# A change to a kernel

A Trainium2 kernel in raw Bass. Each change is traced through the code before it is run; then its result is given, and at the end why.

## The inputs

From the reference program:

~~~python
kernel_name = 'mk_gnn_preln_d4_gnn_r64_570b59'
~~~

The reference program's inputs, by name, type and shape:

~~~text
x: float32 [100000, 64]
src: int32 [25000]
dst: int32 [25000]
edge_attr_32: float32 [25000, 32]
L0_gnn_W_msg_w: float32 [64, 160]
L0_gnn_W_msg_b: float32 [64]
L0_gnn_W_w: float32 [128, 160]
L0_gnn_W_b: float32 [128]
L0_gnn_a: float32 [128, 1]
L1_gnn_fc_w: float32 [64, 64]
L1_gnn_fc_b: float32 [64]
L2_gnn_W1: float32 [64, 64]
L2_gnn_b1: float32 [64]
L2_gnn_W2: float32 [64, 64]
L2_gnn_b2: float32 [64]
L3_gnn_W1: float32 [64, 64]
L3_gnn_b1: float32 [64]
L3_gnn_W2: float32 [64, 64]
L3_gnn_b2: float32 [64]
~~~

## The kernel

This version passes the check below. Parts that the changes do not touch are left out, as marked.

~~~python
from contextlib import ExitStack
import concourse.bass as bass
from concourse import mybir
from concourse.alu_op_type import AluOpType as ALU
F32 = mybir.dt.float32
F16 = mybir.dt.float16
I32 = mybir.dt.int32
ACT = mybir.ActivationFunctionType
P = 128
N = 100000
E = 25000
F = 64
EF = 32
TILES = -(-E // P)
EPAD = TILES * P
GT = 4
GROUPS = TILES // GT
W = GT * P
# ... lines 19 to 21 left out
HALF = TILES // 2
# ... lines 23 to 28 left out
class Step:
    def __init__(self, h, off):
        self.h, self.off = h, off
    def at(self, c=0):
        return self.h * UNROLL + (self.off + c)
    def back(self, lag):
        return Step(self.h, self.off - lag)
    def ring(self, r):
        return self.off % r
    def turn(self, r):
        return self.h * (UNROLL // r) + self.off // r
def need(eng, sem, value, cap=None):
    if isinstance(value, int):
        if value <= 0:
            return
        if cap is not None:
            value = min(value, cap)
    eng.wait_ge(sem, value)
def pool_need(eng, s, sem, value):
# ... lines 48 to 50 left out
    eng.sem_inc(s["passed"], 1)
def pipeline(eng, n, parts):
    most = max(lag for lag, _ in parts)
    def slot(h, off, check):
        for lag, fn in parts:
            if not check or 0 <= off - lag < n:
                fn(Step(h, off - lag))
    head = -(-(most + UNROLL + 1) // UNROLL) * UNROLL
    tail = n // UNROLL * UNROLL
    for t in range(head):
        slot(0, t, True)
    with eng.Fori(head // UNROLL, tail // UNROLL) as h:
        for j in range(UNROLL):
            slot(h, j, False)
    for t in range(tail, n + most):
        slot(0, t, True)
def build(nc, A, out):
    with ExitStack() as top:
        def sb(name, shape, dt=F32, ctx=top):
            return ctx.enter_context(nc.sbuf_tensor(name, shape, dt))
        def dram(name, shape, dt=F32):
            return nc.dram_tensor(name, shape, dt).ap()
        bank = [top.enter_context(nc.psum_tensor(f"bank{i}", [P, 512], F32)) for i in range(8)]
        C = dict(
            ident=sb("ident", [P, P]), center=sb("center", [P, P]), mean=sb("mean", [P, P]),
# ... lines 76 to 78 left out
            take_sum=sb("take_sum", [P, F]),
            src=sb("src_i", [P, TILES], I32), dst=sb("dst_i", [P, TILES], I32),
            scat=sb("scat_i", [P, TILES], I32), slot=sb("slot_i", [P, TILES], I32),
            slotf=sb("slot_f", [P, TILES]), oscale=sb("oscale", [P, TILES]))
# ... lines 83 to 91 stand in the diff
            res=[dram(f"res{i}", (F, EPAD)) for i in range(3)],
            own=[dram(f"self{i}", (F, EPAD)) for i in range(4)],
            h3=dram("h3_cols", (F, EPAD)))
        K = dict(nc=nc, A=A, out=out, bank=bank, C=C, D=D, sb=sb)
        with ExitStack() as ctx:
            hist = index_phase(K, ctx)
            table_phase(K, ctx, hist)
# ... lines 99 to 103 left out
        for stage in "BCDEF":
            edge_phase(K, stage)
def sems(nc, ctx, prefix, names):
    def made(name, keys):
        return {k: one(f"{prefix}_{name}{k}", ctx, nc) for k in keys}
    out = {}
    for name, _, ring in (n.partition(":") for n in names.split()):
        if ring == "n":
            out[name] = made(name, (1, 2, 3))
        elif ring:
            out[name] = made(name, range(int(ring)))
        else:
            out[name] = one(f"{prefix}_{name}", ctx, nc)
    return out
def one(name, ctx, nc):
    sem = nc.alloc_semaphore(name)
    ctx.phase_sems.append(sem)
    return sem
class Phase:
    def __init__(self, nc):
        self.nc, self.buffers, self.phase_sems = nc, ExitStack(), []
    def enter_context(self, buffer):
        return self.buffers.enter_context(buffer)
# ... lines 127 to 133 left out
def index_phase(K, outer):
    nc, A, C, D, bank = K["nc"], K["A"], K["C"], K["D"], K["bank"]
# ... lines 136 to 140 left out
    with Phase(nc) as ctx:
        def sb(name, shape, dt=F32):
            return ctx.enter_context(nc.sbuf_tensor(name, shape, dt))
# ... lines 144 to 164 left out
        s = sems(nc, ctx, "ix", "cleared loaded weights pool v pe evac rows")
        mark = {}
        with nc.Block() as block:
            NW = 9 + 8 + 10
            @block.vector
            def _(v):
# ... lines 171 to 189 left out
                link(v.tensor_tensor(C["center"][:, :], C["center"][:, :], C["ident"][:, :], ALU.add))
# ... lines 191 to 196 left out
                v.wait_ge(s["loaded"], 9 * 16)
                link(v.tensor_copy(ef[:, :, :], ed[:, :, :]))
                same, last = q[:, 0, :], q[:, 1, :]
# ... lines 200 to 246 left out
            def _(g):
                g.memset(C["ident"][:, :], 0.0).then_inc(s["pool"], 1)
                g.wait_ge(s["pool"], 1)
                g.affine_select(out=C["ident"][:, :], in_=C["ident"][:, :], compare_op=ALU.not_equal, fill=1.0,
                                base=0, pattern=[[-1, P]], channel_multiplier=1).then_inc(s["pool"], 1)
                g.iota(io[:, :], pattern=[[1, LO]], base=0, channel_multiplier=0).then_inc(s["pool"], 1)
                g.iota(tn[:, :], pattern=[[P, TILES]], base=P, channel_multiplier=0).then_inc(s["pool"], 1)
                g.iota(pn[:, :], pattern=[[0, 1]], base=0, channel_multiplier=1).then_inc(s["pool"], 1)
            @block.sync
            def _(sp):
                def load(dst_ap, src_ap, sem=s["weights"]):
                    sp.dma_start(dst_ap, src_ap).then_inc(sem, 16)
                sp.wait_ge(s["cleared"], 1)
                full = (HALF - 1) * 256
# ... lines 261 to 278 left out
                for tile_, name in ((wm, "L0_gnn_W_msg_w"), (ww, "L0_gnn_W_w")):
                    load(tile_[:, 0:F], A[name][:, 0:F])
                    load(tile_[:, F:96], A[name][:, 2 * F:160])
                    load(tile_[:, 96:160], A[name][:, F:2 * F])
                load(wb[:, :], A["L0_gnn_W_b"].rearrange("(f o) -> f o", o=1))
                load(a_col[:, :], A["L0_gnn_a"])
                load(fcw[:, :], A["L1_gnn_fc_w"])
                load(C["fc"][F:F + 1, :], A["L1_gnn_fc_b"].rearrange("(o f) -> o f", o=1), s["rows"])
# ... lines 287 to 295 stand in the diff
                pe.matmul(bank[0][0:1, 0:HALF], q[:, 4, 255:256], C["ident"][0:HALF, 0:HALF], start=True, stop=True)
                pe.matmul(bank[0][0:1, 128:128 + HALF], q[:, 3, 255:256], C["ident"][0:HALF, 0:HALF],
                          start=True, stop=True).then_inc(s["pe"], 1)
# ... lines 299 to 301 left out
                for i, a in enumerate((ef[:, 0, :], ef[:, 1, :], q[:, 2, :], q[:, 1, :])):
                    for j in range(2):
                        last = pe.transpose(bank[2 + i][:, 128 * j:128 * j + HALF], a[:, 128 * j:128 * j + P],
                                            C["ident"][0:HALF, 0:HALF])
                last.then_inc(s["pe"], 1)
                pe.wait_ge(s["v"], mark["a"])
                pe.wait_ge(s["weights"], NW * 16)
# ... lines 309 to 321 left out
def table_phase(K, outer, H):
    nc, A, C, D, bank = K["nc"], K["A"], K["C"], K["D"], K["bank"]
    with Phase(nc) as ctx:
        def sb(name, shape, dt=F32):
            return ctx.enter_context(nc.sbuf_tensor(name, shape, dt))
# ... lines 327 to 336 left out
        ring = sb("x_ring", [P, 2, GT * F])
        idx_ring = sb("x_idx_ring", [P, 2, GT], I32)
        s = sems(nc, ctx, "tb", "hot counted v rooted stored indexed gathered:2 kept:2 passed")
        with nc.Block() as block:
# ... lines 341 to 375 left out
            def _(pe):
                def count(g):
                    k = g.ring(R)
                    first = isinstance(g.at(), int) and g.at() == 0
                    final = isinstance(g.at(), int) and g.at() == TILES - 1
                    pe.wait_ge(s["hot"], g.at(1))
                    for m in range(2):
# ... lines 383 to 387 left out
                        last = pe.matmul(bank[2 + m][0:HALF, :], d_h2[:, k, part], d_lo[:, k, :], start=False,
# ... lines 389 to 395 left out
            def _(sp):
                def keep(g):
# ... lines 398 to 412 left out
def unit_phase(K, kind):
    nc, A, C, D, bank = K["nc"], K["A"], K["C"], K["D"], K["bank"]
# ... lines 415 to 418 left out
    with Phase(nc) as ctx:
        def sb(name, r, shape=W, dt=F32):
            return ctx.enter_context(nc.sbuf_tensor(f"{kind}_{name}", [P, r, shape], dt))
        x_in, xT, h1, x2, h2, res = sb("x_in", 4), sb("xT", 2), sb("h1", 2), sb("x2", 4), sb("h2", 2), sb("res", 2)
        act2, x3, h3, act3, y, x4, rows = (sb("act2", 2), sb("x3", 4), sb("h3", 2), sb("act3", 2), sb("y", 1),
                                           sb("x4", 2), sb("rows", 2))
        square, std, rstd = (sb(a, 3) for a in ("square", "std", "rstd"))
# ... lines 426 to 452 left out
        with nc.Block() as block:
            @block.sync
            def _(sp):
                def load(g):
# ... lines 457 to 460 left out
                def keep(i):
# ... lines 462 to 482 left out
                parts = [(0, load)] + [keep(i) for i in range(len(kept))]
# ... lines 484 to 498 left out
            def _(pe):
                def turn(g):
                    pe.wait_ge(s["loaded"][g.ring(4)], g.turn(4) * 16 + 16)
                    need(pe, s["xT"], g.at(), n)
                    for j in range(GT):
                        last = pe.transpose(bank[0][:, j * P:j * P + P], x_in[:, g.ring(4), j * P:j * P + P],
                                            C["ident"][:, :])
                    last.then_inc(s["turned"], 1)
                def center(i, src, ready, r):
# ... lines 508 to 513 left out
                def variance(i):
# ... lines 515 to 538 left out
                def turn_back(g):
                    pe.wait_ge(s["x4"], g.at(1))
                    need(pe, s["out_rows"], g.at())
                    for j in range(GT):
                        last = pe.transpose(bank[7][:, j * P:j * P + P], x4[:, g.ring(2), j * P:j * P + P],
                                            C["ident"][:, :])
                    last.then_inc(s["outT"], 1)
                parts = [variance(1)]
# ... lines 547 to 556 left out
            def _(act_):
# ... lines 558 to 565 left out
                def squares(i):
# ... lines 567 to 578 left out
                def deviation(i):
# ... lines 580 to 585 left out
                def relu(i):
# ... lines 587 to 598 left out
                parts = [log_var(1)]
# ... lines 600 to 607 left out
            def _(v):
                reads = {1: bool(convs), 2: True, 3: node}
                def normalise(i):
                    def part(g):
# ... lines 612 to 618 left out
                        if i == 1 and convs:
# ... lines 620 to 622 left out
                            v.tensor_tensor(x2[:, g.ring(4), :], xT[:, g.ring(2), :], h1[:, g.ring(2), :],
                                            ALU.add).then_inc(s["x2"], 1)
                        if i == 2:
# ... lines 626 to 628 left out
                            v.tensor_tensor(res[:, g.ring(2), :], x2[:, g.ring(4), :], h2[:, g.ring(2), :],
                                            ALU.add).then_inc(s["res"], 1)
                    return NORM_LAG[i], part
                def layer2(g):
                    v.wait_ge(s["conv2"][2], g.at(1))
                    v.wait_ge(s["res"], g.at(1))
# ... lines 635 to 637 left out
                    v.scalar_tensor_tensor(x3[:, g.ring(4), :], bank[6][:, :], C["bias"][:, 1:2],
                                           res[:, g.ring(2), :], ALU.add, ALU.add).then_inc(s["x3"], 1)
                def layer3(g):
# ... lines 641 to 643 left out
                    v.scalar_tensor_tensor(y[:, 0, :], bank[6][:, :], C["bias"][:, 3:4], h3[:, g.ring(2), :],
                                           ALU.add, ALU.add).then_inc(s["y"], 1)
# ... lines 646 to 648 left out
                    v.scalar_tensor_tensor(x4[:, g.ring(2), :], y[:, 0, :], 0.0, x3[:, g.ring(4), :],
                                           ALU.max, ALU.add).then_inc(s["x4"], 1)
                parts = [normalise(1)]
# ... lines 652 to 656 left out
def gather(s, eng, table, rows, idx, ring, idx_ring, per, width, reader, count):
    def fetch(g):
        k = g.ring(2)
        pool_need(eng, s, reader[k], g.turn(2) * count)
        eng.tensor_copy(idx_ring[:, k, 0:per], idx[:, bass.ds(g.at() * per, per)]).then_inc(s["indexed"], 1)
        pool_need(eng, s, s["indexed"], g.at(1))
        for j in range(per):
            eng.indirect_dma_start(
                out=ring[:, k, j * width:(j + 1) * width], out_offset=None, in_=table,
                in_offset=bass.IndirectOffsetOnAxis(ap=idx_ring[:, k, j:j + 1], axis=0),
                bounds_check=rows - 1, oob_is_err=False).then_inc(s["gathered"][k], 16)
    pipeline(eng, TILES // per, [(0, fetch)])
    for k in range(2):
        eng.wait_ge(s["gathered"][k], (TILES // per - k + 1) // 2 * 16 * per)
def look_up(K, s, eng, ring, idx_ring):
    C = K["C"]
    def fetch(g):
        k = g.ring(2)
        pool_need(eng, s, s["copied"], g.at(-1) * 2)
        eng.tensor_copy(idx_ring[:, k, :], C["src"][:, bass.ds(g.at() * GT, GT)]) \
            .then_inc(s["indexed"], 1)
# ... lines 678 to 683 left out
    def copy(g):
# ... lines 685 to 687 left out
        eng.tensor_copy(C["slotf"][:, bass.ds(g.at() * GT, GT)], got[:, :, 0]).then_inc(s["copied"], 1)
        eng.tensor_copy(C["oscale"][:, bass.ds(g.at() * GT, GT)], got[:, :, 1]).then_inc(s["copied"], 1)
    pipeline(eng, GROUPS, [(0, fetch), (1, copy)])
def mask_phase(K):
    nc, C, D, bank = K["nc"], K["C"], K["D"], K["bank"]
    with Phase(nc) as ctx:
        loc = ctx.enter_context(nc.sbuf_tensor("loc", [P, 2, TILES], F32))
        turned = ctx.enter_context(nc.sbuf_tensor("mask_rows", [HALF, 3, 2, P], F32))
        s = sems(nc, ctx, "mk", "made turned copied stored")
        with nc.Block() as block:
            @block.vector
            def _(v):
# ... lines 700 to 702 left out
                v.tensor_tensor(loc[:, 1, :], loc[:, 0, :], C["oscale"][:, :], ALU.mult).then_inc(s["made"], 1)
                v.wait_ge(s["turned"], 1)
                for i in range(3):
                    last = v.tensor_copy(turned[:, i, :, :].rearrange("p j c -> p (j c)"), bank[i][0:HALF, 0:2 * P])
                last.then_inc(s["copied"], 1)
            @block.tensor
            def _(pe):
                pe.wait_ge(s["made"], 2)
                for i, a in enumerate((loc[:, 0, :], loc[:, 1, :], C["oscale"][:, :])):
                    for j in range(2):
                        last = pe.transpose(bank[i][0:HALF, j * P:j * P + P], a[:, j * HALF:(j + 1) * HALF],
                                            C["ident"][:, :])
                last.then_inc(s["turned"], 1)
# ... lines 716 to 722 stand in the diff
def pair_cols(pairs, g):
    return pairs[bass.ds(g.at() * (GT // 2), GT // 2), :, :].rearrange("q (h f) n -> f (q h) n", h=2)
def cols(a, g):
    return a[:, bass.ds(g.at() * W, W)]
def spread(row, g, partitions):
    return row[:, bass.ds(g.at() * W, W)].broadcast_to([partitions, W])
def attention_phase(K):
    nc, A, C, D, bank = K["nc"], K["A"], K["C"], K["D"], K["bank"]
    n = GROUPS
    with Phase(nc) as ctx:
        def sb(name, p, r, w=W):
            return ctx.enter_context(nc.sbuf_tensor(f"at_{name}", [p, r, w], F32))
        feat, xd, hd, same = sb("feat", P, 4), sb("xd", F, 4), sb("hd", F, 4), sb("same", P, 4)
        edge_in = sb("edge_in", P, 4, GT * 64)
        seam, z, logit, peak = sb("seam", P, 2), sb("z", P, 2), sb("logit", P, 2), sb("peak", P, 2, W + 1)
        da, db = sb("da", P, 2), sb("db", P, 2)
# ... lines 739 to 745 stand in the diff
                 "turned rows res_stored:2 rows_stored:2 pe_passed")
        with nc.Block() as block:
            @block.sync
            def _(sp):
                def load(g):
# ... lines 751 to 756 left out
                    def get(dst, src):
                        sp.dma_start(dst, src).then_inc(s["loaded"][k], 16)
# ... lines 759 to 768 left out
                    else:
                        get(e[:, :, 0:EF],
                            A["edge_attr_32"][bass.ds(g.at() * W, W), :].rearrange("(t p) f -> p t f", p=P))
                def load_x(g):
                    k = g.ring(4)
                    need(sp, s["x1"], g.at(-3), n)
                    sp.dma_start(xd[:, k, :].rearrange("p (t c) -> p t c", c=P), pair_cols(D["dst_pairs"][0], g)) \
                        .then_inc(s["loaded_x"][k], 16)
                def keep(g):
# ... lines 778 to 788 stand in the diff
            def loaded(g):
                return g.turn(4) * 64 + (80 if isinstance(g.at(), int) and g.at() == n - 1 else 64)
            @block.gpsimd
# ... lines 792 to 794 left out
            def _(pe):
                def turn_edges(g):
                    k = g.ring(4)
                    pe.wait_ge(s["loaded"][k], loaded(g))
                    need(pe, s["edge_copied"], g.at())
                    pe.sem_inc(s["pe_passed"], 1)
                    for t in range(GT):
                        last = pe.matmul(bank[0][64:P, t * P:t * P + P], edge_in[:, k, t * 64:t * 64 + 64],
                                         C["ident"][:, :], start=True, stop=True)
                    last.then_inc(s["edge_turned"], 1)
                def logits(g):
# ... lines 806 to 810 left out
                    pe.matmul(bank[1][:, :], C["v_d"][:, :], hd[:, k, :], start=False, stop=True).then_inc(s["logits"], 1)
                def mix(g):
                    k = g.ring(2)
                    pe.wait_ge(s["total"], g.at(1))
                    need(pe, s["agg"], g.at())
                    pe.sem_inc(s["pe_passed"], 1)
                    pe.matmul(bank[2][0:F, :], C["wm_se"][:, :], total[0:96, k, :], start=True, stop=True)
                    pe.matmul(bank[3][0:F, :], C["take_sum"][:, :], total[:, k, :], start=True, stop=True)
                    pe.matmul(bank[4][0:F, :], C["wm_d"][:, :], hd[:, g.ring(4), :], start=True, stop=True) \
                        .then_inc(s["mixed"], 1)
                def center(g):
# ... lines 822 to 828 stand in the diff
                    need(pe, s["std"], g.at())
                    pe.sem_inc(s["pe_passed"], 1)
                    pe.matmul(bank[6][0:F, :], C["mean"][0:F, 0:F], square[:, g.ring(2), :], start=True, stop=True) \
                        .then_inc(s["var"], 1)
                def turn(g):
                    pe.wait_ge(s["h1"], g.at(1))
                    need(pe, s["rows"], g.at())
                    pe.sem_inc(s["pe_passed"], 1)
                    for t in range(GT):
# ... lines 838 to 844 stand in the diff
                def copy_edges(g):
                    act.wait_ge(s["edge_turned"], g.at(1))
                    need(act, s["part"], g.at(-3), n)
                    need(act, s["logits"], g.at(-3), n)
                    act.activation(feat[F:P, g.ring(4), :], bank[0][F:P, :], ACT.Copy).then_inc(s["edge_copied"], 1)
                def bias_logits(g):
                    act.wait_ge(s["logits"], g.at(1))
# ... lines 852 to 854 left out
                def weights(g):
# ... lines 856 to 862 left out
                def invert_sum(g):
# ... lines 864 to 868 left out
                    act.activation(inv[:, k, :], lnsum[:, k, :], ACT.Exp, scale=-1.0).then_inc(s["inv"], 1)
                def relu_agg(g):
# ... lines 871 to 873 left out
                    act.activation(relu[:, k, :], agg[:, k, :], ACT.Relu, bias=C["bias"][0:F, 4:5]).then_inc(s["relu"], 1)
                def squares(g):
                    act.wait_ge(s["centered"], g.at(1))
                    need(act, s["var"], g.at(-1), n)
                    act.activation(square[:, g.ring(2), :], bank[5][0:F, :], ACT.Square).then_inc(s["squared"], 1)
                def deviation(g):
                    k = g.ring(2)
                    act.wait_ge(s["var"], g.at(1))
                    act.activation(std[:, k, :], bank[6][0:F, :], ACT.Ln, bias=C["eps"][0:F, 0:1]).then_inc(s["std"], 1)
                    act.wait_ge(s["std"], g.at(1))
                    need(act, s["h1"], g.at(-1), n)
                    act.activation(rstd[:, k, :], std[:, k, :], ACT.Exp, scale=-0.5).then_inc(s["rstd"], 1)
                def copy_rows(g):
# ... lines 887 to 894 stand in the diff
                    k = g.ring(2)
                    v.wait_ge(s["relu"], g.at(1))
# ... lines 897 to 903 stand in the diff
                    need(v, s["total"], g.at(-1), n)
                    v.tensor_tensor(part[:, k, :], feat[:, g.ring(4), :], weight[:, k, :], ALU.mult) \
                        .then_inc(s["part"], 1)
# ... lines 907 to 909 left out
                    need(v, s["total"], g.at())
                    first = isinstance(g.at(), int) and g.at() == 0
                    v.tensor_tensor_scan(total[:, k, :], decay[:, k, :], part[:, k, :],
                                         0.0 if first else total[:, 1 - k, W - 1:W], ALU.mult, ALU.add) \
                        .then_inc(s["total"], 1)
                def maxima(g):
                    k = g.ring(2)
                    first = isinstance(g.at(), int) and g.at() == 0
# ... lines 918 to 927 left out
                    else:
                        v.tensor_copy(peak[:, k, 0:1], peak[:, 1 - k, W:W + 1]).then_inc(s["peak_in"], 1)
# ... lines 930 to 938 left out
                    v.tensor_tensor(da[:, k, :], seam[:, k, :], peak[:, k, 0:W], ALU.add).then_inc(s["da"], 1)
                    v.wait_ge(s["da"], g.at(1))
                    v.tensor_tensor(da[:, k, :], da[:, k, :], peak[:, k, 1:W + 1], ALU.subtract).then_inc(s["dd"], 1)
                def divide(g):
# ... lines 943 to 945 left out
                    v.tensor_tensor(scaled[:, k, :], bank[2][0:F, :], inv[:, k, :], ALU.mult).then_inc(s["scaled"], 1)
                    v.wait_ge(s["scaled"], g.at(1))
                    need(v, s["relu"], g.at(-1), n)
                    v.tensor_tensor(agg[:, k, :], bank[4][0:F, :], scaled[:, k, :], ALU.add).then_inc(s["agg"], 1)
                def normalise(g):
                    k = g.ring(2)
                    v.wait_ge(s["rstd"], g.at(1))
                    need(v, s["turned"], g.at(-1), n)
                    need(v, s["res"], g.at(-1), n)
                    v.scalar_tensor_tensor(h1[:, k, :], bank[5][0:F, :], 0.0, rstd[:, k, :], ALU.max, ALU.mult) \
# ... lines 956 to 968 stand in the diff
    i = "BCDEF".index(stage)
    first, mid, norm, last = stage == "B", stage in "CE", stage in "BD", stage == "F"
    KR = F + 1 if first else F
    weight = C["fc"][:, :] if first else C["wconv"][0:F, i - 1, 0:F]
    bias = None if first else C["bias"][0:F, i - 1:i]
    with Phase(nc) as ctx:
        def sb(name, p, r, w=W, dt=F32):
# ... lines 976 to 993 stand in the diff
        kept = [] if last else [(hs, s["hs"], D["own"][i])]
        if first:
            kept.append((res, s["res"], D["res"][1]))
        if stage == "D":
            kept.append((h, s["h"], D["h3"]))
        def kept_free(eng, g):
            if kept:
                need(eng, s["kept"][g.ring(2)], g.turn(2) * (16 * len(kept)))
        with nc.Block() as block:
            @block.sync
            def _(sp):
                def load(g):
                    k = g.ring(4)
# ... lines 1007 to 1025 stand in the diff
                    if norm:
                        get(base[:, k, :], cols(D["res"][0 if first else 1], g))
# ... lines 1028 to 1033 stand in the diff
                        sp.wait_ge(made, g.at(1))
                        sp.dma_start(cols(at, g), buf[:, k, :]).then_inc(s["kept"][k], 16)
                def keep_x(g):
                    k = g.ring(4)
                    sp.wait_ge(s["x"], g.at(1))
                    sp.dma_start(cols(D["res"][2], g), x[:, k, :]).then_inc(s["kept_x"][k], 16)
                def keep_rows(g):
                    k = g.ring(2)
# ... lines 1042 to 1049 stand in the diff
                if not last:
                    for k in range(2):
                        sp.wait_ge(s["kept"][k], (n - k + 1) // 2 * 16 * len(kept))
                        sp.wait_ge(s["rows_stored"][k], (n - k + 1) // 2 * 16)
            def loaded(g):
                return g.turn(4) * (16 * NL) + 16 * NL
            @block.gpsimd
            def _(gp):
                def fetch(g):
                    k = g.ring(2)
                    pool_need(gp, s, s["gs"] if first else s["turned"], g.at(-1))
                    gp.tensor_copy(idx_ring[:, k, :], C["slot"][:, bass.ds(g.at() * GT, GT)]).then_inc(s["indexed"], 1)
                    pool_need(gp, s, s["indexed"], g.at(1))
                    for j in range(GT):
                        gp.indirect_dma_start(
                            out=ring[:, k, j * F:(j + 1) * F], out_offset=None, in_=D["rows"][i],
                            in_offset=bass.IndirectOffsetOnAxis(ap=idx_ring[:, k, j:j + 1], axis=0),
                            bounds_check=EPAD, oob_is_err=False).then_inc(s["gathered"][k], 16)
                def send(g):
                    k = g.ring(2)
                    pool_need(gp, s, s["sent"][k], g.turn(2) * (16 * GT))
                    gp.tensor_copy(sent_idx[:, k, :], C["scat"][:, bass.ds(g.at() * GT, GT)]).then_inc(s["sent_indexed"], 1)
                    pool_need(gp, s, s["sent_indexed"], g.at(1))
                    pool_need(gp, s, s["rows"], g.at(1))
                    for j in range(GT):
                        gp.indirect_dma_start(
# ... lines 1076 to 1082 stand in the diff
            @block.tensor
            def _(pe):
                def turn(g):
                    k = g.ring(2)
                    if first:
                        pe.wait_ge(s["gs"], g.at(1))
                    else:
                        pe.wait_ge(s["gathered"][k], g.turn(2) * (16 * GT) + 16 * GT)
                    need(pe, s["part"], g.at(-1), n)
                    pe.sem_inc(s["pe_passed"], 1)
                    for t in range(GT):
                        fin = pe.transpose(bank[k][0:F, t * P:t * P + P], src_turned[:, k, t * F:t * F + F],
                                           C["ident"][:, :])
                    fin.then_inc(s["turned"], 1)
                def product(g):
                    k = g.ring(2)
                    pe.wait_ge(s["total"] if first else s["full"], g.at(1))
                    need(pe, s["scaled"], g.at(-1), n)
                    pe.sem_inc(s["pe_passed"], 1)
                    pe.matmul(bank[2 + k][0:F, :], weight, (total if first else full)[:, k, :],
# ... lines 1103 to 1111 stand in the diff
                    need(pe, s["std"], g.at())
                    pe.sem_inc(s["pe_passed"], 1)
                    pe.matmul(bank[5][0:F, :], C["mean"][0:F, 0:F], square[:, g.ring(2), :], start=True, stop=True) \
# ... lines 1115 to 1128 stand in the diff
                def relu(g):
                    k = g.ring(2)
                    act.wait_ge(s["scaled"], g.at(1))
                    need(act, s["hs"], g.at(-1), n)
                    act.activation(h[:, k, :], scaled[:, k, :], ACT.Relu, bias=bias).then_inc(s["h"], 1)
# ... lines 1134 to 1140 stand in the diff
                    act.activation(std[:, k, :], bank[5][0:F, :], ACT.Ln, bias=C["eps"][0:F, 0:1]).then_inc(s["std"], 1)
                    act.wait_ge(s["std"], g.at(1))
                    need(act, s["h"], g.at(-1), n)
                    act.activation(rstd[:, k, :], std[:, k, :], ACT.Exp, scale=-0.5).then_inc(s["rstd"], 1)
                def copy_rows(g):
                    k = g.ring(2)
                    act.wait_ge(s["turned_back"], g.at(1))
                    if last:
# ... lines 1149 to 1157 stand in the diff
                    k = g.ring(2)
                    v.wait_ge(s["product"], g.at(1))
                    need(v, s["h"] if mid else (s["y"] if last else s["x"]), g.at(-1), n)
                    v.tensor_tensor(scaled[:, k, :], bank[2 + k][0:F, :], factor[:, g.ring(4), :], ALU.mult) \
                        .then_inc(s["scaled"], 1)
# ... lines 1163 to 1171 stand in the diff
                        v.tensor_tensor(x[:, g.ring(4), :], scaled[:, k, :], base[:, g.ring(4), :], ALU.add).then_inc(s["x"], 1)
                    elif norm:
                        v.scalar_tensor_tensor(x[:, g.ring(4), :], scaled[:, k, :], bias, base[:, g.ring(4), :],
                                               ALU.add, ALU.add).then_inc(s["x"], 1)
                    else:
                        need(v, s["x"], g.at(-1), n)
                        v.scalar_tensor_tensor(y[:, k, :], scaled[:, k, :], bias, h3in[:, g.ring(4), :],
                                               ALU.add, ALU.add).then_inc(s["y"], 1)
                        v.wait_ge(s["y"], g.at(1))
                        v.scalar_tensor_tensor(x[:, g.ring(4), :], y[:, k, :], 0.0, base[:, g.ring(4), :],
                                               ALU.max, ALU.add).then_inc(s["x"], 1)
                def sum_runs(g):
                    k = g.ring(2)
                    start = isinstance(g.at(), int) and g.at() == 0
                    v.wait_ge(s["turned"], g.at(1))
# ... lines 1187 to 1193 left out
                    v.tensor_tensor_scan(total[:, k, :], same[:, g.ring(4), :], part[:, g.ring(4), :],
                                         0.0 if start else total[:, 1 - k, W - 1:W], ALU.mult, ALU.add) \
                        .then_inc(s["total"], 1)
                    if not first:
                        v.wait_ge(s["total"], g.at(1))
                        need(v, s["product"], g.at(-1), n)
                        v.tensor_tensor(full[:, k, :], total[:, k, :], before[:, g.ring(4), :], ALU.add) \
                            .then_inc(s["full"], 1)
                def normalise(g):
                    k = g.ring(2)
                    v.wait_ge(s["rstd"], g.at(1))
# ... lines 1205 to 1211 stand in the diff
                        kept_free(v, g)
                        v.tensor_tensor(res[:, k, :], x[:, g.ring(4), :], h[:, k, :], ALU.add).then_inc(s["res"], 1)
                def scale(g):
                    k = g.ring(2)
# ... lines 1216 to 1222 stand in the diff
                    v.wait_ge(s["loaded"][g.ring(4)], loaded(g))
                    need(v, s["part"], g.at(-1), n)
                    v.tensor_tensor(given[:, k, :], own[:, g.ring(4), :], local[:, g.ring(4), :], ALU.mult) \
                        .then_inc(s["given"], 1)
                    if first:
                        v.wait_ge(s["gathered"][k], g.turn(2) * (16 * GT) + 16 * GT)
                        need(v, s["turned"], g.at(-1), n)
                        v.tensor_tensor(
                            gs[:, k, :].rearrange("p (t f) -> p t f", f=F),
# ... lines 1232 to 1240 stand in the diff
def kernel(**inputs):
    import numpy as _np
    import concourse.bacc as _bacc
    from concourse import mybir as _mybir
# ... lines 1245 to 1256 left out
~~~

## The check

Each version is built for the chip and then run in the instruction-level simulator with its race detector on. The run must end, and the outputs must be finite and agree with the reference within bounds. A version can fail by a data race, a semaphore race, a deadlock, NaN or inf, wrong values, a read of memory that it has not written, or a refusal by the build. The simulator fills memory that was never written with NaN and refuses most reads of bytes that still belong to an earlier tile.

## Change 1, to the kernel above

~~~diff
--- before.py
+++ after.py
@@ -83,9 +83,9 @@
         D = dict(
             xs=dram("xs_rows", (EPAD, F)), xd=dram("xd_rows", (EPAD, F)),
             table=dram("node_table", (HI * LO, 2)),
-            same=dram("same_row", (1, EPAD)), f1=dram("f1_row", (1, EPAD)), f2=dram("f2_row", (1, EPAD)),
-            local=dram("local_row", (1, EPAD)), localo=dram("localo_row", (1, EPAD)),
+            same=dram("same_row", (1, EPAD)), f2=dram("f2_row", (1, EPAD)),
             osc=dram("osc_row", (1, EPAD)),
+            row_sets=[dram(f"row_set{i}", (1, 3, EPAD)) for i in range(2)],
             src_pairs=[dram(f"src_pairs{i}", (TILES // 2, P, P)) for i in range(5)],
             dst_pairs=[dram(f"dst_pairs{i}", (TILES // 2, P, P)) for i in range(2)],
             rows=[dram(f"slot_rows{i}", (EPAD + 1, F)) for i in range(5)],
@@ -287,9 +287,11 @@
                 for i in range(5):
                     load(D["rows"][i][ZERO_ROW:ZERO_ROW + 1, :], zrow[:, :], s["rows"])
                 sp.wait_ge(s["v"], mark["f"])
-                for row, i in ((D["same"], 0), (D["f1"], 5), (D["f2"], 6)):
+                sets = D["row_sets"]
+                for row, i in ((D["same"], 0), (D["f2"], 6), (sets[0][:, 1, :], 0), (sets[0][:, 2, :], 5),
+                               (sets[1][:, 1, :], 0), (sets[1][:, 2, :], 6)):
                     load(row.rearrange("o (p c) -> (o p) c", c=256), q[:, i, :], s["rows"])
-                sp.wait_ge(s["rows"], 9 * 16)
+                sp.wait_ge(s["rows"], 12 * 16)
             @block.tensor
             def _(pe):
                 pe.wait_ge(s["v"], mark["scan"])
@@ -716,7 +718,7 @@
             @block.sync
             def _(sp):
                 sp.wait_ge(s["copied"], 1)
-                for i, row in enumerate((D["local"], D["localo"], D["osc"])):
+                for i, row in enumerate((D["row_sets"][1][:, 0, :], D["row_sets"][0][:, 0, :], D["osc"])):
                     sp.dma_start(row.rearrange("o (j t c) -> (o t) j c", j=2, t=HALF), turned[:, i, :, :]) \
                         .then_inc(s["stored"], 16)
                 sp.wait_ge(s["stored"], 48)
@@ -739,7 +741,8 @@
         decay, weight = sb("decay", P, 2), sb("weight", P, 2)
         part, total = sb("part", P, 2), sb("total", P, 2)
         lnsum, inv, scaled, agg, relu = (sb(a, F, 2) for a in ("lnsum", "inv", "scaled", "agg", "relu"))
-        x1, square, std, rstd, h1, res = (sb(a, F, 2) for a in ("x1", "square", "std", "rstd", "h1", "res"))
+        x1, square, std, rstd, h1, res = (sb(a, F, 4 if a == "x1" else 2) for a in
+                                            ("x1", "square", "std", "rstd", "h1", "res"))
         rows = sb("rows", P, 2, GT * F)
         s = sems(nc, ctx, "at", "filled loaded:4 loaded_x:4 edge_turned edge_copied seam logits z logit peak peak_in da db dd decay "
                  "weight part total mixed lnsum inv scaled agg relu x1 centered squared var std rstd h1 res "
@@ -778,11 +781,13 @@
                     k = g.ring(2)
                     sp.wait_ge(s["res"], g.at(1))
                     sp.dma_start(cols(D["res"][0], g), res[:, k, :]).then_inc(s["res_stored"][k], 16)
+                def keep_rows(g):
+                    k = g.ring(2)
                     sp.wait_ge(s["rows"], g.at(1))
                     sp.dma_start(tile_rows(D["rows"][0], g), rows[:, k, :].rearrange("p (t f) -> p t f", f=F)) \
                         .then_inc(s["rows_stored"][k], 16)
                 sp.wait_ge(s["filled"], 1)
-                pipeline(sp, n, [(6, keep), (0, load), (2, load_x)])
+                pipeline(sp, n, [(8, keep_rows), (7, keep), (0, load), (2, load_x)])
                 for k in range(2):
                     sp.wait_ge(s["res_stored"][k], (n - k + 1) // 2 * 16)
                     sp.wait_ge(s["rows_stored"][k], (n - k + 1) // 2 * 16)
@@ -822,7 +827,7 @@
                     pe.wait_ge(s["x1"], g.at(1))
                     need(pe, s["h1"], g.at())
                     pe.sem_inc(s["pe_passed"], 1)
-                    pe.matmul(bank[5][0:F, :], C["center"][0:F, 0:F], x1[:, g.ring(2), :], start=True, stop=True) \
+                    pe.matmul(bank[5][0:F, :], C["center"][0:F, 0:F], x1[:, g.ring(4), :], start=True, stop=True) \
                         .then_inc(s["centered"], 1)
                 def variance(g):
                     pe.wait_ge(s["squared"], g.at(1))
@@ -838,7 +843,7 @@
                         last = pe.transpose(bank[7][:, t * F:t * F + F], h1[:, g.ring(2), t * P:t * P + P],
                                             C["ident"][0:F, 0:F])
                     last.then_inc(s["turned"], 1)
-                pipeline(pe, n, [(1, logits), (3, mix), (4, center), (0, turn_edges), (5, turn), (4, variance)])
+                pipeline(pe, n, [(3, mix), (5, variance), (1, logits), (6, turn), (0, turn_edges), (4, center)])
             @block.scalar
             def _(act):
                 act.preload_act_table_set("natural_log_exp_and_others")
@@ -887,8 +892,8 @@
                     act.wait_ge(s["turned"], g.at(1))
                     need(act, s["rows_stored"][g.ring(2)], g.turn(2) * 16)
                     act.activation(rows[:, g.ring(2), :], bank[7][:, 0:GT * F], ACT.Copy).then_inc(s["rows"], 1)
-                pipeline(act, n, [(1, bias_logits), (3, invert_sum), (4, squares), (0, copy_edges), (1, weights),
-                                  (3, relu_agg), (4, deviation), (5, copy_rows)])
+                pipeline(act, n, [(3, invert_sum), (5, deviation), (1, bias_logits), (3, relu_agg), (6, copy_rows),
+                                  (0, copy_edges), (4, squares), (1, weights)])
             @block.vector
             def _(v):
                 def residual(g):
@@ -897,7 +902,7 @@
                     v.wait_ge(s["loaded_x"][g.ring(4)], g.turn(4) * 16 + 16)
                     need(v, s["centered"], g.at(-1), n)
                     need(v, s["res"], g.at(-1), n)
-                    v.tensor_tensor(x1[:, k, :], xd[:, g.ring(4), :], relu[:, k, :], ALU.add).then_inc(s["x1"], 1)
+                    v.tensor_tensor(x1[:, g.ring(4), :], xd[:, g.ring(4), :], relu[:, k, :], ALU.add).then_inc(s["x1"], 1)
                 def sum_runs(g):
                     k = g.ring(2)
                     v.wait_ge(s["weight"], g.at(1))
@@ -956,13 +961,13 @@
                         .then_inc(s["h1"], 1)
                     v.wait_ge(s["h1"], g.at(1))
                     need(v, s["res_stored"][k], g.turn(2) * 16)
-                    v.tensor_tensor(res[:, k, :], x1[:, k, :], h1[:, k, :], ALU.add).then_inc(s["res"], 1)
+                    v.tensor_tensor(res[:, k, :], x1[:, g.ring(4), :], h1[:, k, :], ALU.add).then_inc(s["res"], 1)
                 def seams(g):
                     k = g.ring(2)
                     v.wait_ge(s["loaded"][g.ring(4)], loaded(g))
                     need(v, s["dd"], g.at(-1), n)
                     v.tensor_scalar(seam[:, k, :], same[:, g.ring(4), :], FAR, -FAR, ALU.mult, ALU.add).then_inc(s["seam"], 1)
-                pipeline(v, n, [(4, residual), (2, sum_runs), (1, maxima), (3, divide), (4, normalise), (0, seams)])
+                pipeline(v, n, [(4, residual), (2, sum_runs), (3, divide), (5, normalise), (1, maxima), (0, seams)])
 def edge_phase(K, stage):
     nc, A, C, D, bank = K["nc"], K["A"], K["C"], K["D"], K["bank"]
     n = GROUPS
@@ -976,18 +981,20 @@
             return ctx.enter_context(nc.sbuf_tensor(f"{stage}_{name}", [p, r, w], dt))
         ring, idx_ring = sb("ring", P, 2, GT * F), sb("idx_ring", P, 2, GT, I32)
         sent_idx = sb("sent_idx", P, 2, GT, I32)
-        own, local = sb("own", F, 4), sb("local", F, 4)
-        same, factor, nfactor, before, base, h3in = (sb(a, KR if a == "same" else F, 4) for a in
-                                                     ("same", "factor", "nfactor", "before", "base", "h3in"))
+        own, nfactor, before, base, h3in = (sb(a, F, 4) for a in ("own", "nfactor", "before", "base", "h3in"))
+        sets = ctx.enter_context(nc.sbuf_tensor(f"{stage}_sets", [KR, 4, 3, W], F32))
+        local, same, factor = sets[0:F, :, 0, :], sets[:, :, 1, :], sets[0:F, :, 2, :]
         given, part = sb("given", F, 2), sb("part", KR, 4)
         total, full, scaled, x, y = sb("total", KR, 2), sb("full", F, 2), sb("scaled", F, 2), sb("x", F, 4), sb("y", F, 2)
         square, std, rstd, h, hs, res = (sb(a, F, 2) for a in ("square", "std", "rstd", "h", "hs", "res"))
+        SCALE = 4 if norm else 3
+        TURN_BACK = SCALE + 1 if not last else 3
         gs = sb("gs", P, 2, GT * F)
         rows = sb("rows", P, 2, GT * F)
-        s = sems(nc, ctx, stage, "indexed gathered:2 passed loaded:4 gs turned given part total full product scaled y x "
+        s = sems(nc, ctx, stage, "indexed gathered:2 passed loaded:4 loaded_late:4 gs turned given part total full product scaled y x "
                  "centered squared var std rstd h hs res turned_back rows kept:2 kept_x:4 rows_stored:2 sent:2 sent_indexed "
                  "pe_passed")
-        NL = 4 + (not first) + (2 if first else 0) + (norm) + (2 if last else 0)
+        NL = 2 + 1 + norm + 2 * last
         src_turned = gs if first else ring
         hs_buf = x if last else hs
         made_last = s["x"] if last else s["hs"]
@@ -1007,19 +1014,15 @@
                     need(sp, s["given"], g.at(-3), n)
                     need(sp, s["total"], g.at(-3), n)
                     need(sp, s["scaled"], g.at(-3), n)
-                    need(sp, s["x"], g.at(-3), n) if not mid else need(sp, s["hs"], g.at(-3), n)
-                    if not last:
-                        need(sp, s["hs"], g.at(-3), n)
+                    need(sp, s["hs"] if mid else s["x"], g.at(-3), n)
                     if not first:
                         need(sp, s["full"], g.at(-3), n)
                     def get(dst, src):
                         sp.dma_start(dst, src).then_inc(s["loaded"][k], 16)
                     get(own[:, k, :].rearrange("p (t c) -> p t c", c=P), pair_cols(D["src_pairs"][i], g))
-                    get(local[:, k, :], spread(D["localo"] if first else D["local"], g, F))
-                    get(same[:, k, :], spread(D["same"], g, KR))
-                    get(factor[:, k, :], spread(D["f1"] if first else D["f2"], g, F))
+                    get(sets[:, k, :, :], D["row_sets"][0 if first else 1][:, :, bass.ds(g.at() * W, W)]
+                        .broadcast_to([KR, 3, W]))
                     if first:
-                        get(nfactor[:, k, :], spread(D["f2"], g, F))
                         get(part[F:F + 1, k, :], D["osc"][:, bass.ds(g.at() * W, W)])
                     else:
                         get(before[:, k, :], cols(D["own"][i - 1], g))
@@ -1028,6 +1031,10 @@
                     if last:
                         get(base[:, k, :], cols(D["res"][2], g))
                         get(h3in[:, k, :], cols(D["h3"], g))
+                def load_late(g):
+                    k = g.ring(4)
+                    need(sp, s["hs"], g.at(-3), n)
+                    sp.dma_start(nfactor[:, k, :], spread(D["f2"], g, F)).then_inc(s["loaded_late"][k], 16)
                 def keep(g):
                     k = g.ring(2)
                     for buf, made, at in kept:
@@ -1042,8 +1049,9 @@
                     sp.wait_ge(s["rows"], g.at(1))
                     sp.dma_start(tile_rows(D["rows"][i + 1], g), rows[:, k, :].rearrange("p (t f) -> p t f", f=F)) \
                         .then_inc(s["rows_stored"][k], 16)
-                parts = [] if last else [(6, keep_rows), (5, keep)]
-                pipeline(sp, n, ([(4, keep_x)] if stage == "D" else []) + parts + [(0, load)])
+                parts = [] if last else [(TURN_BACK + 2, keep_rows), (SCALE + 2, keep)]
+                pipeline(sp, n, ([(4, keep_x)] if stage == "D" else []) + parts + [(0, load)]
+                         + ([(2, load_late)] if norm else []))
                 if stage == "D":
                     for k in range(4):
                         sp.wait_ge(s["kept_x"][k], (n - k + 3) // 4 * 16)
@@ -1076,7 +1084,7 @@
                             out=K["out"], out_offset=bass.IndirectOffsetOnAxis(ap=sent_idx[:, k, j:j + 1], axis=0),
                             in_=rows[:, k, j * F:(j + 1) * F], in_offset=None,
                             bounds_check=N - 1, oob_is_err=False).then_inc(s["sent"][k], 16)
-                pipeline(gp, n, [(0, fetch)] + ([(5, send)] if last else []))
+                pipeline(gp, n, [(0, fetch)] + ([(TURN_BACK + 1, send)] if last else []))
                 if last:
                     for k in range(2):
                         gp.wait_ge(s["sent"][k], (n - k + 1) // 2 * 16 * GT)
@@ -1103,9 +1111,9 @@
                               start=True, stop=True).then_inc(s["product"], 1)
                 def center(g):
                     pe.wait_ge(s["x"], g.at(1))
-                    need(pe, s["h"], g.at())
+                    need(pe, s["h"], g.at(-1), n)
                     pe.sem_inc(s["pe_passed"], 1)
-                    pe.matmul(bank[4][0:F, :], C["center"][0:F, 0:F], x[:, g.ring(4), :], start=True, stop=True) \
+                    pe.matmul(bank[4 + 3 * g.ring(2)][0:F, :], C["center"][0:F, 0:F], x[:, g.ring(4), :], start=True, stop=True) \
                         .then_inc(s["centered"], 1)
                 def variance(g):
                     pe.wait_ge(s["squared"], g.at(1))
@@ -1115,14 +1123,14 @@
                         .then_inc(s["var"], 1)
                 def turn_back(g):
                     pe.wait_ge(made_last, g.at(1))
-                    need(pe, s["rows"], g.at(-1), n)
+                    need(pe, s["rows"], g.at())
                     pe.sem_inc(s["pe_passed"], 1)
                     for t in range(GT):
-                        fin = pe.transpose(bank[6 + g.ring(2)][:, t * F:t * F + F],
+                        fin = pe.transpose(bank[6][:, t * F:t * F + F],
                                            hs_buf[:, g.ring(4 if last else 2), t * P:t * P + P], C["ident"][0:F, 0:F])
                     fin.then_inc(s["turned_back"], 1)
-                parts = [(2, product)] + ([(3, center)] if norm else []) + [(4, turn_back)]
-                pipeline(pe, n, parts + ([(3, variance)] if norm else []) + [(0, turn)])
+                parts = [(1, turn), (2, product)] + ([(4, variance)] if norm else []) + [(TURN_BACK, turn_back)]
+                pipeline(pe, n, parts + ([(3, center)] if norm else []))
             @block.scalar
             def _(act):
                 act.preload_act_table_set("natural_log_exp_and_others")
@@ -1134,7 +1142,7 @@
                 def squares(g):
                     act.wait_ge(s["centered"], g.at(1))
                     need(act, s["var"], g.at(-1), n)
-                    act.activation(square[:, g.ring(2), :], bank[4][0:F, :], ACT.Square).then_inc(s["squared"], 1)
+                    act.activation(square[:, g.ring(2), :], bank[4 + 3 * g.ring(2)][0:F, :], ACT.Square).then_inc(s["squared"], 1)
                 def deviation(g):
                     k = g.ring(2)
                     act.wait_ge(s["var"], g.at(1))
@@ -1149,9 +1157,9 @@
                         need(act, s["sent"][k], g.turn(2) * (16 * GT))
                     else:
                         need(act, s["rows_stored"][k], g.turn(2) * 16)
-                    act.activation(rows[:, k, :], bank[6 + k][:, 0:GT * F], ACT.Copy).then_inc(s["rows"], 1)
-                parts = ([(2, relu)] if mid else []) + ([(3, squares)] if norm else []) + [(4, copy_rows)]
-                pipeline(act, n, parts + ([(3, deviation)] if norm else []))
+                    act.activation(rows[:, k, :], bank[6][:, 0:GT * F], ACT.Copy).then_inc(s["rows"], 1)
+                parts = ([(2, relu)] if mid else []) + ([(4, deviation)] if norm else [])
+                pipeline(act, n, parts + [(TURN_BACK, copy_rows)] + ([(3, squares)] if norm else []))
             @block.vector
             def _(v):
                 def finish(g):
@@ -1163,9 +1171,9 @@
                     if mid:
                         return
                     v.wait_ge(s["scaled"], g.at(1))
-                    need(v, s["turned_back"] if last else s["centered"], g.at(-1), n)
+                    need(v, s["turned_back"] if last else s["centered"], g.at(-3), n)
                     if norm and first:
-                        need(v, s["res"], g.at(-1), n)
+                        need(v, s["res"], g.at(-3), n)
                     if stage == "D":
                         need(v, s["kept_x"][g.ring(4)], g.turn(4) * 16)
                     if first:
@@ -1205,7 +1213,7 @@
                     need(v, s["hs"], g.at(-1), n)
                     if stage == "D":
                         kept_free(v, g)
-                    v.scalar_tensor_tensor(h[:, k, :], bank[4][0:F, :], 0.0, rstd[:, k, :], ALU.max, ALU.mult) \
+                    v.scalar_tensor_tensor(h[:, k, :], bank[4 + 3 * k][0:F, :], 0.0, rstd[:, k, :], ALU.max, ALU.mult) \
                         .then_inc(s["h"], 1)
                     if first:
                         v.wait_ge(s["h"], g.at(1))
@@ -1216,7 +1224,9 @@
                     v.wait_ge(s["h"], g.at(1))
                     kept_free(v, g)
                     need(v, s["turned_back"], g.at(-1), n)
-                    v.tensor_tensor(hs[:, k, :], h[:, k, :], (nfactor if first else factor)[:, g.ring(4), :],
+                    if norm:
+                        v.wait_ge(s["loaded_late"][g.ring(4)], g.turn(4) * 16 + 16)
+                    v.tensor_tensor(hs[:, k, :], h[:, k, :], (nfactor if norm else factor)[:, g.ring(4), :],
                                     ALU.mult).then_inc(s["hs"], 1)
                 def give(g):
                     k = g.ring(2)
@@ -1232,9 +1242,8 @@
                             ring[:, k, :].rearrange("p (t f) -> p t f", f=F),
                             C["oscale"][:, bass.ds(g.at() * GT, GT)].rearrange("p (t o) -> p t o", o=1)
                             .broadcast_to([P, GT, F]), ALU.mult).then_inc(s["gs"], 1)
-                parts = [(2, finish), (1, sum_runs)] + ([(3, normalise)] if norm else [])
-                parts += ([] if last else [(3, scale)]) + [(0, give)]
-                pipeline(v, n, parts)
+                parts = [(2, finish), (1, sum_runs)] + ([(4, normalise)] if norm else [])
+                pipeline(v, n, parts + ([] if last else [(SCALE, scale)]) + [(0, give)])
 _INS = ["x", "src", "dst", "edge_attr_32", "L0_gnn_W_msg_w", "L0_gnn_W_msg_b", "L0_gnn_W_w", "L0_gnn_W_b",
         "L0_gnn_a", "L1_gnn_fc_w", "L1_gnn_fc_b", "L2_gnn_W1", "L2_gnn_b1", "L2_gnn_W2", "L2_gnn_b2",
         "L3_gnn_W1", "L3_gnn_b1", "L3_gnn_W2", "L3_gnn_b2"]
~~~

### Trace

1. Hunks in order.
- `D`: `f1`, `local`, `localo` go; `row_sets` (two tensors of 1 x 3 x EPAD) comes.
- Index phase: six row stores on `rows`, wait now 12*16.
- Mask phase: two destinations become plane 0 of each set.
- Attention buffers: `x1` ring 2 to 4.
- Attention SP: `keep` split; lags keep_rows 8, keep 7.
- Attention PE, act and vector: new order and lags; `x1` indexed by ring 4.
- Edge buffers: `sets` [KR,4,3,W] replaces `local`, `same`, `factor`; `SCALE`, `TURN_BACK`, `loaded_late:4`, new `NL`.
- Edge SP: merged load, changed guards, `load_late`, new keep lags.
- Edge Pool: `send` at TURN_BACK+1.
- Edge PE and act: `center` uses bank 4 or 7, `turn_back` only bank 6; new order.
- Edge vector: `finish` guards to at(-3); `scale` waits `loaded_late`; lags 4/4 in norm stages.

2. Counts on `rows` in the index phase. One `fc_b` load, five zero rows and six stores make 12, so 12*16 is the full count (old: 1+5+3=9). Contents: set 0 is localo, same, f1; set 1 is local, same, f2. Stage B used localo/f1 and the others local/f2, matching `row_sets[0 if first else 1]`. All three planes are written before stage B, plane 0 by the mask phase with wait 48.

3. Is `row.rearrange("o (p c) -> (o p) c")` legal when o has stride 3*25088? The size-1 dim o does not fit the stride of p. In the passing mask phase `(o t)` merged o of stride 25088 with t of 98 steps of 128, that is 12544, which does not fit either. The builder therefore accepts a size-1 dim with any stride. Closed.

4. Merged load. The source slice is (1,3,512) broadcast to [KR,3,512]; the destination `sets[:, k, :, :]` has the same shape. Its partition is dim 0 and later dims stay in the row, as the Trainium skill's DMA page asks; a source may repeat. `local`, `same`, `factor` are views, and indexing a view again already happens (`a[:, 128*j:...]`). Size is 4*3*2048 = 24576 bytes, equal to the three old buffers. `x1` adds 4096 bytes; the visible attention buffers sum to about 129 KB, far below 208 KiB.

5. `NL`. B: own, sets, osc, base = 4 = 2+1+1. C/E: own, sets, before = 3. D: own, sets, before, base = 4. F: own, sets, before, base, h3in = 5 = 3+2. All agree. `load_late` increments its own semaphore, 16 per turn, waited as `g.turn(4)*16+16`.

6. Slot reuse in `load(g)`. Slot g%4 was last read for g-4. `given`, `total`, `scaled`, `full` at g-3 cover own/local, same and osc, factor, before. `x` at g-3 covers base and, through y, h3in. Mid stages read factor in `scale`, covered by `hs`. Does D's `scale` read factor after only the x guard? It reads `nfactor if norm`, loaded from f2, whose slot waits `hs` >= g-3. Closed.

7. `x` ring 4 with looser guards. x(g) overwrites x(g-4). Readers: center(g-4), covered by centered >= g-3; B's residual, covered by res >= g-3; D's keep_x, by `kept_x`; F's transpose, by turned_back >= g-3. Each closes.

8. Did anything else depend on the stricter `res` wait? In B, h(g) overwrites the slot that res(g-2) reads. Normally finish(g+2), earlier in the same vector slot, waits res >= g-1. In the last trips, g=47 and 48 with n=49, there is no finish(g+2); finish(48) only waited res >= 45, but h(47) needs res(45), a count of 46. `normalise` still waits hs >= g-1, so hs(45) is complete, and it was issued after res(45) on the vector queue, which the Trainium skill calls strict FIFO. The passing mask phase also signals three copies by the last one alone. The read is over.

9. PSUM in edge stages. turn 0/1, product 2/3, center 4/7, variance 5, turn_back 6: disjoint. center(g) needs h >= g-1, so h(g-2), last reader of bank 4+3k, is done; squares(g-2) precedes it through var and rstd. Bank 5 waits std(g-1), bank 6 waits rows(g-1). No unordered pair of engines remains on a bank.

10. `hs`, `rows`, `kept`. hs(g) waits turned_back(g-2) and kept_free. rows(g) waits rows_stored(g-2) or sent(g-2). B and D send two DMAs per slot on `kept[k]`; only the full 32 per turn is awaited, and group g+2 cannot be sent before that wait. No mixed counts.

11. Deadlock, B/D, slot t=20. PE: turn(19) needs give(19), vector slot 19 (in D gathered(19), Pool slot 19); product(18) needs total(18) (in D full(18)), slot 19; variance(16) needs squared(16), act slot 19; turn_back(15) needs hs(15), vector slot 19; center(17) needs x(17) and h(15), vector slot 19. PE thus depends only on earlier slots. Act: deviation(16), copy_rows(15), squares(17) need PE slot 20 and rows_stored(13), SP slot 20. SP: keep_rows(13) needs rows(13), act slot 18; keep(14) needs hs(14), slot 18; load(20) needs x(16), slot 18; load_late(18) needs hs(14). Vector: normalise(16) needs rstd(16), act slot 20; kept_free(16) needs keep(14), SP slot 20; scale(16) needs load_late(16), SP slot 18. Acyclic.

12. Mid: turn_back(16) and relu(18) at slot 20 need hs(16), vector slot 19; scale(17) needs h(17), act slot 19, and keep(15), SP slot 20. F: copy_rows(17) needs send(15), Pool slot 19, which needs rows(15), act slot 18. Acyclic.

13. Attention slot 20. PE mix(17) needs total(17); variance(15) needs squared(15), act slot 19. logits(19) and turn(14) use slot 19 products. center(16) needs x1(16), first in vector slot 20, and h1(15), from normalise(15), which needs rstd(15) from act deviation(15), which needs variance(15), earlier on PE. maxima(19) follows normalise and needs bias_logits(19), placed after deviation on act; its logits(19) precede center on PE. squares(16) waits center(16), then weights(19) needs maxima(19). res_stored(13) and rows_stored(12) come from keep and keep_rows in SP slot 20, which wait on slot 18. Residual(16) needs res(14), slot 19. No cycle. The left-out guards of maxima and total are unprinted; the printed ones stay consistent.

14. `x1` in four slots keeps guards written for two, so they are stricter than required. Before center(16) reads slot 0, residual(16) wrote slot 0; normalise reads the same index. Bank 5 is held until h1(g-1); bank 6 until std(g-1).

15. First and last trips. `head` covers most+UNROLL+1, so looped groups are at least UNROLL+1; with n=49 `tail` is 48, so last-group special cases remain static. Final SP waits still cover every store.

16. No fault was found. The riskiest new access is the write of h in the last trips of stage B after the loosened `res` guard, closed by `need(v, s["hs"], g.at(-1), n)` with FIFO order. The remaining doubt is left-out lines that may use removed names or orders. The forecast is a pass.

Verdict before the run: it passes the check (chance of passing: 86 in 100).

### Result

The version passed the check.

## Why change 1 passed

A near version deadlocked:

~~~text
DeadlockException: Deadlock detected!
simulate(): machine quiescent with 9 timeline(s) still parked — deadlock:
  Core 0: DVE waits for an instruction of its own.
  The program has branches, so an instruction said to be still to come may never run.
  Core 0: DVE is stuck at I-10823 (TensorTensor, kernel.py:1180): B_res (Sem129) is 0 and must be >= 1. DVE I-10834 (TensorTensor, kernel.py:1222) would add 1, but comes 6 instructions after this wait, on the same engine; 16 more instructions would add to it.
[cut]
~~~

From that version to this one:

~~~diff
--- before.py
+++ after.py
@@ -1172,7 +1172,7 @@
                         return
                     v.wait_ge(s["scaled"], g.at(1))
-                    need(v, s["turned_back"] if last else s["centered"], g.at(-1), n)
+                    need(v, s["turned_back"] if last else s["centered"], g.at(-3), n)
                     if norm and first:
-                        need(v, s["res"], g.at(-1), n)
+                        need(v, s["res"], g.at(-3), n)
                     if stage == "D":
                         need(v, s["kept_x"][g.ring(4)], g.turn(4) * 16)
@@ -1183,5 +1183,4 @@
                                                ALU.add, ALU.add).then_inc(s["x"], 1)
                     else:
-                        need(v, s["turned_back"], g.at(-3), n)
                         need(v, s["x"], g.at(-1), n)
                         v.scalar_tensor_tensor(y[:, k, :], scaled[:, k, :], bias, h3in[:, g.ring(4), :],
~~~

In stage B, `finish` and `normalise` share the vector queue. The list `[(2, finish), (1, sum_runs)]` with `(4, normalise)` puts finish(g) and normalise(g-2) in slot g+2, with finish first. `need(v, s["res"], g.at(-3), n)` asks for a count of g-3, so the last group needed is g-4. Its res is issued in slot g, two slots earlier, so the queue can reach it.

The near version asked for `g.at(-1)`, whose last needed group is g-2. That res is issued later in the same slot. At g=2 the wait wants `B_res` >= 1, and the first add, res(0), stands behind it in slot 4. The message says this: `B_res` is 0, and the add comes 6 instructions later on the same engine.

The looser count is enough for the data because x has four slots: x(g) overwrites x(g-4), which res(g-4) has read. The deciding rule comes from the code's slot order and the message: a wait cannot be met by an instruction behind it on its own queue. The centered wait could stay at `g.at(-1)` without a cycle by the printed lags (not run alone), since center(g-2) belongs to PE slot g+1.

On a chip. No chip run of this version is shown, and a pass in the simulator leaves that open.

The trace in hindsight. The forecast was right. Step 7 decided the data side: x(g) meets x(g-4), and a res count of g-3 covers it. Step 8 rightly followed the h write that the looser guard exposes in the last trips: h(47) needs res(45), a count of 46, ordered through hs(45). Step 11 concludes acyclic for B and D but never places `finish`'s own res wait against `normalise` on the vector queue, the one place where the near version hung. At slot 20 it is finish(18), a count of 15, last group 14, issued in slot 18.

The pass settles for the simulator step 3's question about the rearranged row and step 16's doubt about unprinted lines. Step 13 rested partly on left-out guards of maxima and total, as it says, and on those of logits, which are left out too.

To carry over. When a pipeline stage is moved to a later lag, recount each wait placed on an earlier stage of the same engine: the last group it asks for must be issued before the wait, and the buffer ring must be deep enough for the looser count.
